# First version of the fused DLRM tower: gathers, split-float32r bilinear interactions and a three-layer MLP, hand-synchronised across five engines

A Trainium2 kernel in raw Bass, reviewed for correctness before it was run.

## The reference

~~~python
import numpy as np
import jax
import jax.numpy as jnp
def _softmax(x, axis=-1):
    return jax.nn.softmax(x, axis=axis)
def _gelu(x):
    return jax.nn.gelu(x, approximate=True)
def _silu(x):
    return jax.nn.silu(x)
def _sigmoid(x):
    return jax.nn.sigmoid(x)
def _layernorm(x, axis=-1, eps=1e-05):
    m = jnp.mean(x, axis=axis, keepdims=True)
    v = jnp.var(x, axis=axis, keepdims=True)
    return (x - m) / jnp.sqrt(v + eps)
def _scatter_add(tgt, idx, src, axis=0):
    return tgt.at[idx].add(src)
def _segment_sum(src, seg, n):
    return jax.ops.segment_sum(src, seg, n)
kernel_name = 'mk_dlrm_tower_d1_rec_r8_9e22c7'
def setup_inputs(seed: int=0):
    np.random.seed(seed)
    _w = jnp.asarray
    def _rec_inputs():
        import jax
        import jax.numpy as jnp
        _tk = jax.random.key(seed)
        dense_ctx = jax.random.normal(jax.random.fold_in(_tk, 190), (2048, 16), jnp.float32)
        ids = jnp.stack([jax.random.randint(jax.random.fold_in(_tk, 200 + f), (2048,), 0, v, jnp.int32) for f, v in enumerate([1250, 1250, 12500, 1250, 1250, 12500, 1000, 12500, 1250, 12500, 1250, 125000, 12500, 125000, 1250, 12500, 125000, 125000, 12500, 125000, 1250, 1250, 12500, 1000, 12500, 125000, 1000, 12500, 1250, 12500, 1000, 1250, 1000, 12500, 1000, 1000, 1250, 12500, 1250, 1000])], axis=1)
        tbl_0 = 0.05 * jax.random.normal(jax.random.fold_in(_tk, 500 + 0), (1250, 32), jnp.float32)
        tbl_1 = 0.05 * jax.random.normal(jax.random.fold_in(_tk, 500 + 1), (1250, 32), jnp.float32)
        tbl_2 = 0.05 * jax.random.normal(jax.random.fold_in(_tk, 500 + 2), (12500, 32), jnp.float32)
        tbl_3 = 0.05 * jax.random.normal(jax.random.fold_in(_tk, 500 + 3), (1250, 32), jnp.float32)
        tbl_4 = 0.05 * jax.random.normal(jax.random.fold_in(_tk, 500 + 4), (1250, 32), jnp.float32)
        tbl_5 = 0.05 * jax.random.normal(jax.random.fold_in(_tk, 500 + 5), (12500, 32), jnp.float32)
        tbl_6 = 0.05 * jax.random.normal(jax.random.fold_in(_tk, 500 + 6), (1000, 32), jnp.float32)
        tbl_7 = 0.05 * jax.random.normal(jax.random.fold_in(_tk, 500 + 7), (12500, 32), jnp.float32)
        tbl_8 = 0.05 * jax.random.normal(jax.random.fold_in(_tk, 500 + 8), (1250, 32), jnp.float32)
        tbl_9 = 0.05 * jax.random.normal(jax.random.fold_in(_tk, 500 + 9), (12500, 32), jnp.float32)
        tbl_10 = 0.05 * jax.random.normal(jax.random.fold_in(_tk, 500 + 10), (1250, 32), jnp.float32)
        tbl_11 = 0.05 * jax.random.normal(jax.random.fold_in(_tk, 500 + 11), (125000, 32), jnp.float32)
        tbl_12 = 0.05 * jax.random.normal(jax.random.fold_in(_tk, 500 + 12), (12500, 32), jnp.float32)
        tbl_13 = 0.05 * jax.random.normal(jax.random.fold_in(_tk, 500 + 13), (125000, 32), jnp.float32)
        tbl_14 = 0.05 * jax.random.normal(jax.random.fold_in(_tk, 500 + 14), (1250, 32), jnp.float32)
        tbl_15 = 0.05 * jax.random.normal(jax.random.fold_in(_tk, 500 + 15), (12500, 32), jnp.float32)
        tbl_16 = 0.05 * jax.random.normal(jax.random.fold_in(_tk, 500 + 16), (125000, 32), jnp.float32)
        tbl_17 = 0.05 * jax.random.normal(jax.random.fold_in(_tk, 500 + 17), (125000, 32), jnp.float32)
        tbl_18 = 0.05 * jax.random.normal(jax.random.fold_in(_tk, 500 + 18), (12500, 32), jnp.float32)
        tbl_19 = 0.05 * jax.random.normal(jax.random.fold_in(_tk, 500 + 19), (125000, 32), jnp.float32)
        tbl_20 = 0.05 * jax.random.normal(jax.random.fold_in(_tk, 500 + 20), (1250, 32), jnp.float32)
        tbl_21 = 0.05 * jax.random.normal(jax.random.fold_in(_tk, 500 + 21), (1250, 32), jnp.float32)
        tbl_22 = 0.05 * jax.random.normal(jax.random.fold_in(_tk, 500 + 22), (12500, 32), jnp.float32)
        tbl_23 = 0.05 * jax.random.normal(jax.random.fold_in(_tk, 500 + 23), (1000, 32), jnp.float32)
        tbl_24 = 0.05 * jax.random.normal(jax.random.fold_in(_tk, 500 + 24), (12500, 32), jnp.float32)
        tbl_25 = 0.05 * jax.random.normal(jax.random.fold_in(_tk, 500 + 25), (125000, 32), jnp.float32)
        tbl_26 = 0.05 * jax.random.normal(jax.random.fold_in(_tk, 500 + 26), (1000, 32), jnp.float32)
        tbl_27 = 0.05 * jax.random.normal(jax.random.fold_in(_tk, 500 + 27), (12500, 32), jnp.float32)
        tbl_28 = 0.05 * jax.random.normal(jax.random.fold_in(_tk, 500 + 28), (1250, 32), jnp.float32)
        tbl_29 = 0.05 * jax.random.normal(jax.random.fold_in(_tk, 500 + 29), (12500, 32), jnp.float32)
        tbl_30 = 0.05 * jax.random.normal(jax.random.fold_in(_tk, 500 + 30), (1000, 32), jnp.float32)
        tbl_31 = 0.05 * jax.random.normal(jax.random.fold_in(_tk, 500 + 31), (1250, 32), jnp.float32)
        tbl_32 = 0.05 * jax.random.normal(jax.random.fold_in(_tk, 500 + 32), (1000, 32), jnp.float32)
        tbl_33 = 0.05 * jax.random.normal(jax.random.fold_in(_tk, 500 + 33), (12500, 32), jnp.float32)
        tbl_34 = 0.05 * jax.random.normal(jax.random.fold_in(_tk, 500 + 34), (1000, 32), jnp.float32)
        tbl_35 = 0.05 * jax.random.normal(jax.random.fold_in(_tk, 500 + 35), (1000, 32), jnp.float32)
        tbl_36 = 0.05 * jax.random.normal(jax.random.fold_in(_tk, 500 + 36), (1250, 32), jnp.float32)
        tbl_37 = 0.05 * jax.random.normal(jax.random.fold_in(_tk, 500 + 37), (12500, 32), jnp.float32)
        tbl_38 = 0.05 * jax.random.normal(jax.random.fold_in(_tk, 500 + 38), (1250, 32), jnp.float32)
        tbl_39 = 0.05 * jax.random.normal(jax.random.fold_in(_tk, 500 + 39), (1000, 32), jnp.float32)
        _rk = jax.random.fold_in(_tk, 7)
        W_top1 = 0.0354441 * jax.random.normal(jax.random.fold_in(_tk, 801), (796, 512), jnp.float32)
        W_top2 = 0.0441942 * jax.random.normal(jax.random.fold_in(_tk, 802), (512, 256), jnp.float32)
        W_top3 = 0.0625 * jax.random.normal(jax.random.fold_in(_tk, 803), (256, 1), jnp.float32)
        b_top1 = jnp.zeros((512,), jnp.float32)
        b_top2 = jnp.zeros((256,), jnp.float32)
        return (dense_ctx, ids, tbl_0, tbl_1, tbl_2, tbl_3, tbl_4, tbl_5, tbl_6, tbl_7, tbl_8, tbl_9, tbl_10, tbl_11, tbl_12, tbl_13, tbl_14, tbl_15, tbl_16, tbl_17, tbl_18, tbl_19, tbl_20, tbl_21, tbl_22, tbl_23, tbl_24, tbl_25, tbl_26, tbl_27, tbl_28, tbl_29, tbl_30, tbl_31, tbl_32, tbl_33, tbl_34, tbl_35, tbl_36, tbl_37, tbl_38, tbl_39, W_top1, b_top1, W_top2, b_top2, W_top3)
    dense_ctx, ids, tbl_0, tbl_1, tbl_2, tbl_3, tbl_4, tbl_5, tbl_6, tbl_7, tbl_8, tbl_9, tbl_10, tbl_11, tbl_12, tbl_13, tbl_14, tbl_15, tbl_16, tbl_17, tbl_18, tbl_19, tbl_20, tbl_21, tbl_22, tbl_23, tbl_24, tbl_25, tbl_26, tbl_27, tbl_28, tbl_29, tbl_30, tbl_31, tbl_32, tbl_33, tbl_34, tbl_35, tbl_36, tbl_37, tbl_38, tbl_39, W_top1, b_top1, W_top2, b_top2, W_top3 = _rec_inputs()
    def _L0_rec_setup():
        import jax, jax.numpy as jnp
        import numpy as np
        NUM_FIELDS = 40
        _I_IDX, _J_IDX = np.triu_indices(NUM_FIELDS, k=1)
        key = jax.random.key(seed)
        k1, k2 = jax.random.split(key)
        batch, num_fields, embed_dim = (1024, NUM_FIELDS, 32)
        num_interactions = num_fields * (num_fields - 1) // 2
        embeddings = jax.random.normal(k1, (batch, num_fields, embed_dim), dtype=jnp.float32)
        W = jax.random.normal(k2, (num_interactions, embed_dim, embed_dim), dtype=jnp.float32)
        return {'embeddings': embeddings, 'W': W}
    _L0_rec_all = _L0_rec_setup()
    _L0_rec_in = {k: v for k, v in _L0_rec_all.items() if k in ('W',)}
    del _L0_rec_all
    return {'dense_ctx': dense_ctx, 'ids': ids, 'tbl_0': tbl_0, 'tbl_1': tbl_1, 'tbl_2': tbl_2, 'tbl_3': tbl_3, 'tbl_4': tbl_4, 'tbl_5': tbl_5, 'tbl_6': tbl_6, 'tbl_7': tbl_7, 'tbl_8': tbl_8, 'tbl_9': tbl_9, 'tbl_10': tbl_10, 'tbl_11': tbl_11, 'tbl_12': tbl_12, 'tbl_13': tbl_13, 'tbl_14': tbl_14, 'tbl_15': tbl_15, 'tbl_16': tbl_16, 'tbl_17': tbl_17, 'tbl_18': tbl_18, 'tbl_19': tbl_19, 'tbl_20': tbl_20, 'tbl_21': tbl_21, 'tbl_22': tbl_22, 'tbl_23': tbl_23, 'tbl_24': tbl_24, 'tbl_25': tbl_25, 'tbl_26': tbl_26, 'tbl_27': tbl_27, 'tbl_28': tbl_28, 'tbl_29': tbl_29, 'tbl_30': tbl_30, 'tbl_31': tbl_31, 'tbl_32': tbl_32, 'tbl_33': tbl_33, 'tbl_34': tbl_34, 'tbl_35': tbl_35, 'tbl_36': tbl_36, 'tbl_37': tbl_37, 'tbl_38': tbl_38, 'tbl_39': tbl_39, 'W_top1': W_top1, 'b_top1': b_top1, 'W_top2': W_top2, 'b_top2': b_top2, 'W_top3': W_top3, 'L0_rec_W': _L0_rec_in['W']}
def reference(dense_ctx, ids, tbl_0, tbl_1, tbl_2, tbl_3, tbl_4, tbl_5, tbl_6, tbl_7, tbl_8, tbl_9, tbl_10, tbl_11, tbl_12, tbl_13, tbl_14, tbl_15, tbl_16, tbl_17, tbl_18, tbl_19, tbl_20, tbl_21, tbl_22, tbl_23, tbl_24, tbl_25, tbl_26, tbl_27, tbl_28, tbl_29, tbl_30, tbl_31, tbl_32, tbl_33, tbl_34, tbl_35, tbl_36, tbl_37, tbl_38, tbl_39, W_top1, b_top1, W_top2, b_top2, W_top3, L0_rec_W):
    import jax
    import jax.numpy as jnp
    def _L0_rec_ref(embeddings, W):
        import jax, jax.numpy as jnp
        import numpy as np
        NUM_FIELDS = 40
        _I_IDX, _J_IDX = np.triu_indices(NUM_FIELDS, k=1)
        vi = embeddings[:, _I_IDX, :]
        vj = embeddings[:, _J_IDX, :]
        return jnp.einsum('bke,kef,bkf->bk', vi, W, vj)
    e = jnp.stack([tbl_0[ids[:, 0]], tbl_1[ids[:, 1]], tbl_2[ids[:, 2]], tbl_3[ids[:, 3]], tbl_4[ids[:, 4]], tbl_5[ids[:, 5]], tbl_6[ids[:, 6]], tbl_7[ids[:, 7]], tbl_8[ids[:, 8]], tbl_9[ids[:, 9]], tbl_10[ids[:, 10]], tbl_11[ids[:, 11]], tbl_12[ids[:, 12]], tbl_13[ids[:, 13]], tbl_14[ids[:, 14]], tbl_15[ids[:, 15]], tbl_16[ids[:, 16]], tbl_17[ids[:, 17]], tbl_18[ids[:, 18]], tbl_19[ids[:, 19]], tbl_20[ids[:, 20]], tbl_21[ids[:, 21]], tbl_22[ids[:, 22]], tbl_23[ids[:, 23]], tbl_24[ids[:, 24]], tbl_25[ids[:, 25]], tbl_26[ids[:, 26]], tbl_27[ids[:, 27]], tbl_28[ids[:, 28]], tbl_29[ids[:, 29]], tbl_30[ids[:, 30]], tbl_31[ids[:, 31]], tbl_32[ids[:, 32]], tbl_33[ids[:, 33]], tbl_34[ids[:, 34]], tbl_35[ids[:, 35]], tbl_36[ids[:, 36]], tbl_37[ids[:, 37]], tbl_38[ids[:, 38]], tbl_39[ids[:, 39]]], axis=1)
    z = _L0_rec_ref(e, L0_rec_W)
    z = z.reshape(z.shape[0], -1)
    h = jnp.concatenate([z, dense_ctx], axis=1)
    h = jnp.maximum(h @ W_top1 + b_top1, 0.0)
    h = jnp.maximum(h @ W_top2 + b_top2, 0.0)
    y = h @ W_top3
    return y
_drawn_inputs = setup_inputs
def setup_inputs(seed=0):
    import zlib
    import numpy as np
    out = dict(_drawn_inputs(seed))
    spreads = {'b_top1': (0.0, 0.1), 'b_top2': (0.0, 0.1)}
    factors = {}
    for name, (base, spread) in spreads.items():
        noise = np.random.default_rng([zlib.crc32(name.encode()), seed]).standard_normal(out[name].shape)
        drawn = base * np.exp(spread * noise) if base else spread * noise
        out[name] = jnp.asarray(drawn.astype(out[name].dtype))
    for name, factor in factors.items():
        out[name] = (out[name] * factor).astype(out[name].dtype)
    return out
~~~

## The kernel

A first version; none has passed the check yet.

The kernel processes the batch in eight chunks of 256. For each chunk it gathers forty embedding fields, transposes them on the tensor engine, and forms all 780 bilinear interactions as float32r matmuls whose operands are split into a high and a low part to keep fp32 accuracy. The vector engine multiplies by the other field, a staircase matmul sums over partitions, and the last part of the first top layer and the other two top layers of one chunk run inside the next chunk's interaction loop. A static schedule (`QUADS`, `PREP`, `splits_at`, `pieces_at`) places every step, and counting semaphores tie the engines together.

~~~python
from contextlib import ExitStack
import concourse.bass as bass
from concourse import mybir
F32 = mybir.dt.float32
F32R = mybir.dt.float32r
I32 = mybir.dt.int32
ALU = mybir.AluOpType
ACT = mybir.ActivationFunctionType
P = 128
BATCH, FIELDS, EMB = 2048, 40, 32
DENSE = 16
H1, H2 = 512, 256
CHUNK = 256
TILES = CHUNK // P
CHUNKS = BATCH // CHUNK
GROUP = 8
GROUPS = FIELDS // GROUP
LO = P // GROUP
HI = EMB // LO
SOURCES = FIELDS // 2
ORDER = [1, 0] + list(range(2, SOURCES))
QUADS = [(n, m, t, 2 * m % GROUP == 0 and t == 2 * m // GROUP)
         for n, m in enumerate(ORDER) for t in range(2 * m // GROUP + 1)]
NQ = len(QUADS)
START = [min(q for q, x in enumerate(QUADS) if x[0] == n) for n in range(SOURCES)]
END = [max(q for q, x in enumerate(QUADS) if x[0] == n) for n in range(SOURCES)]
G_START = [START[GROUP // 2 * g] for g in range(GROUPS)]
G_LAST = [max(q for q, x in enumerate(QUADS) if x[2] == g) for g in range(GROUPS)]
BLOCKS = [(q, s, h) for q, x in enumerate(QUADS) for s in range(2) if s or not x[3] for h in range(HI)]
BLOCK_AT = {b: n for n, b in enumerate(BLOCKS)}
NB = len(BLOCKS)
PIECE = 8
PIECES = -(-NB // PIECE)
ZQ = P // GROUP
Z_TILES = -(-NQ // ZQ)
Z_END = [min(ZQ * (k + 1), NQ) for k in range(Z_TILES)]
DENSE_ROW = GROUP * (NQ % ZQ)
O1, O2 = H1 // P, H2 // P
LAG = 3
T1_AT = 3
T2_AT = 8
T3_AT = 17
assert NQ % 6 == 0 and DENSE_ROW % 32 == 0 and DENSE_ROW + DENSE <= P and DENSE_ROW
def field_prep():
    prep = []
    for n in range(SOURCES):
        back = START[n - 1] if n else START[-1] - NQ
        if n % (GROUP // 2) == 0:
            prep.append((START[n] - 3, "V", n // (GROUP // 2)))
            prep.append((START[n] - 2, "E", n))
        else:
            prep.append((max(back, START[n] - 3), "E", n))
    return prep
PREP = field_prep()
def prep_at(pos):
    for place, (p, kind, i) in enumerate(PREP):
        if p == pos:
            yield 0, kind, i, place
        if p + NQ == pos:
            yield 1, kind, i, place
def splits_at(pos):
    for g in range(GROUPS):
        if G_START[g] - 4 == pos:
            yield 0, g
        if G_START[g] - 4 + NQ == pos:
            yield 1, g
def pieces_at(pos):
    def upto(p):
        last = min(p + 4, NQ - 1)
        return BLOCK_AT[(last, 1, HI - 1)] // PIECE + 1
    return range(upto(pos - 1) if pos else 0, upto(pos))
def build(nc, ids, tables, w, dense, w1, b1, w2, b2, w3, ident, staircase, out):
    with ExitStack() as ctx:
        def sb(name, shape, dt=F32):
            return ctx.enter_context(nc.sbuf_tensor(name, shape, dt))
        def psum(name, shape):
            return ctx.enter_context(nc.psum_tensor(name, shape, F32))
        def sem(name):
            return ctx.enter_context(nc.semaphore(name))
        w_sb = sb("w_sb", [P, NB, P])
        stage = sb("stage", [P, 2, PIECE * P])
        ids_all = sb("ids_all", [P, CHUNKS * TILES * FIELDS], I32)
        ids_now = sb("ids_now", [P, TILES, FIELDS], I32)
        raw = sb("raw", [P, TILES, FIELDS, EMB])
        hl = sb("hl", [P, 2, TILES, GROUP, 2, EMB])
        et = sb("et", [P, 2, 2, CHUNK])
        v = sb("v", [P, GROUPS, HI, CHUNK])
        prod = sb("prod", [P, 2, 2, HI, CHUNK])
        s_sb = sb("s_sb", [P, 3, 2, CHUNK])
        zt = sb("zt", [P, 2, 2, CHUNK])
        w1_sb = sb("w1_sb", [P, Z_TILES, 2, H1])
        w2_sb = sb("w2_sb", [P, O1, H2])
        w3_sb = sb("w3_sb", [P, O2])
        b1_sb = sb("b1_sb", [P, O1])
        b2_sb = sb("b2_sb", [P, O2])
        h1_sb = sb("h1_sb", [P, O1, CHUNK])
        h2_sb = sb("h2_sb", [P, O2, CHUNK])
        y_sb = sb("y_sb", [1, CHUNK])
        id_sb = sb("id_sb", [P, P])
        stair = sb("stair", [P, 2 * P - GROUP])
        a_ps = psum("a_ps", [P, 2, 2, HI, CHUNK])
        z_ps = psum("z_ps", [P, 2, CHUNK])
        t_ps = psum("t_ps", [P, 2, CHUNK])
        h_ps = psum("h_ps", [P, O1, CHUNK])
        const_in = sem("const_in")
        ids_in = sem("ids_in")
        top_in = sem("top_in")
        w_in = [sem(f"w_in{i}") for i in range(2)]
        ids_copied = sem("ids_copied")
        gathered = [sem(f"gathered{g}") for g in range(GROUPS)]
        w_rounded = sem("w_rounded")
        w_ready = sem("w_ready")
        h_split = sem("h_split")
        l_split = sem("l_split")
        v_transposed = sem("v_transposed")
        e_transposed = sem("e_transposed")
        v_ready = sem("v_ready")
        e_ready = sem("e_ready")
        a_ready = sem("a_ready")
        multiplied = sem("multiplied")
        s_ready = sem("s_ready")
        summed = sem("summed")
        z_ready = sem("z_ready")
        dense_in = sem("dense_in")
        top1_done = sem("top1_done")
        h1_ready = sem("h1_ready")
        top2_done = sem("top2_done")
        h2_ready = sem("h2_ready")
        top3_done = sem("top3_done")
        y_ready = sem("y_ready")
        y_out = sem("y_out")
        def chunks(eng, body, tail):
            body(0, True, False)
            with eng.Fori(1, CHUNKS - 1) as c:
                body(c, False, False)
            body(CHUNKS - 1, False, True)
            tail(CHUNKS)
        block = ctx.enter_context(nc.Block())
        @block.sync
        def _(sp):
            sp.dma_start(ids_all[:], ids).then_inc(ids_in, 16)
            for p in range(PIECES):
                if p >= 2:
                    sp.wait_ge(w_ready, p - 1)
                n = min(PIECE, NB - p * PIECE) * P
                for copy in range(4):
                    sp.dma_start(stage[32 * copy:32 * copy + 32, p % 2, 0:n],
                                 w[:, p * PIECE * P:p * PIECE * P + n]).then_inc(w_in[p % 2], 16)
            def dense_of(c):
                sp.wait_ge(top1_done, c * Z_TILES + 2)
                sp.dma_start(zt[DENSE_ROW:DENSE_ROW + DENSE, 1, 0, :],
                             dense[:, bass.ds(c * CHUNK, CHUNK)]).then_inc(dense_in, 16)
            def result_of(c):
                sp.wait_ge(y_ready, c + 1)
                sp.dma_start(out[:, bass.ds(c * CHUNK, CHUNK)], y_sb[:]).then_inc(y_out, 16)
            dense_of(0)
            with sp.Fori(1, CHUNKS) as c:
                result_of(c - 1)
                dense_of(c)
            result_of(CHUNKS - 1)
            sp.wait_ge(y_out, 16 * CHUNKS)
        @block.gpsimd
        def _(pool):
            def body(c, first):
                if not first:
                    for g in range(GROUPS):
                        pool.wait_ge(gathered[g], 16 * TILES * GROUP * c)
                nc.gpsimd.tensor_copy(ids_now[:].rearrange("p t f -> p (t f)"),
                                      ids_all[:, bass.ds(c * TILES * FIELDS, TILES * FIELDS)]).then_inc(ids_copied, 1)
                pool.wait_ge(ids_copied, c + 1)
                for g in range(GROUPS):
                    if not first:
                        pool.wait_ge(l_split, GROUPS * (c - 1) + g + 1)
                        pool.wait_ge(v_transposed, GROUPS * (c - 1) + g + 1)
                    for t in range(TILES):
                        for f in range(GROUP * g, GROUP * g + GROUP):
                            pool.indirect_dma_start(
                                out=raw[:, t, f, :], out_offset=None, in_=tables[f],
                                in_offset=bass.IndirectOffsetOnAxis(ap=ids_now[:, t, f:f + 1], axis=0),
                            ).then_inc(gathered[g], 16)
            pool.wait_ge(ids_in, 16)
            body(0, True)
            with pool.Fori(1, CHUNKS) as c:
                body(c, False)
        @block.tensor
        def _(pe):
            mm = nc.tensor.matmul
            def transposes(c, kind, i, place, first):
                if not (first and place == 0):
                    k = PREP[place - 1][1]
                    idx = PREP[place - 1][2]
                    cc = c if place else c - 1
                    if k == "V":
                        pe.wait_ge(v_ready, GROUPS * cc + idx + 1)
                    else:
                        pe.wait_ge(e_ready, SOURCES * cc + idx + 1)
                if kind == "V":
                    pe.wait_ge(gathered[i], 16 * TILES * GROUP * (c + 1))
                    for h in range(HI):
                        for t in range(TILES):
                            fields = raw[:, t, GROUP * i:GROUP * i + GROUP, :].rearrange("p f e -> p (f e)")
                            last = nc.tensor.transpose(
                                t_ps[:, h, P * t:P * t + P],
                                fields[:, h::HI], id_sb[:])
                    last.then_inc(v_transposed, 1)
                else:
                    g = ORDER[i] * 2 // GROUP
                    pe.wait_ge(l_split, GROUPS * c + g + 1)
                    j = 2 * ORDER[i] % GROUP
                    for t in range(TILES):
                        pair = hl[:, g % 2, t, j:j + 2].rearrange("p j s e -> p (j s e)")
                        last = nc.tensor.transpose(t_ps[:, 0, P * t:P * t + P], pair, id_sb[:])
                    last.then_inc(e_transposed, 1)
            def a_of(c, q, first):
                n, m, t, half = QUADS[q]
                if not (first and q < 2):
                    pe.wait_ge(multiplied, NQ * c + q - 1)
                if q == START[n]:
                    pe.wait_ge(e_ready, SOURCES * c + n + 1)
                if first:
                    pe.wait_ge(w_ready, BLOCK_AT[(q, 1, HI - 1)] // PIECE + 1)
                for s in range(half, 2):
                    for h in range(HI):
                        last = mm(a_ps[:, q % 2, s, h, :],
                                  w_sb[:, BLOCK_AT[(q, s, h)], :].bitcast(F32R),
                                  et[:, n % 2, s, :].bitcast(F32R), start=True, stop=True)
                last.then_inc(a_ready, 1)
            def sum_of(c, q, first):
                half = int(QUADS[q][3])
                pe.wait_ge(s_ready, NQ * c + q + 1)
                k = q // ZQ
                if q % ZQ == 0 and not (first and k == 0):
                    pe.wait_ge(z_ready, Z_TILES * c + k)
                at = P - GROUP - GROUP * (q % ZQ)
                mm(z_ps[:, half:2, :], stair[:, at:at + P], s_sb[:, q % 3, half:2, :],
                   start=q % ZQ == 0, stop=q + 1 == Z_END[k], skip_group_check=True).then_inc(summed, 1)
            def top1(c, k, unit, first):
                s, o = divmod(unit, O1)
                if unit == 0:
                    pe.wait_ge(z_ready, Z_TILES * c + k + 1)
                    if k == 0:
                        if first:
                            pe.wait_ge(top_in, 16 * 5)
                        else:
                            pe.wait_ge(y_ready, c)
                    if k == Z_TILES - 1:
                        pe.wait_ge(dense_in, 16 * (c + 1))
                rows = P if k < Z_TILES - 1 else DENSE_ROW if s else DENSE_ROW + DENSE
                last = mm(h_ps[:, o, :], w1_sb[0:rows, k, s, P * o:P * o + P], zt[0:rows, k % 2, s, :],
                          start=k == 0 and s == 0 and o % 2 == 0, stop=k == Z_TILES - 1 and s == 1,
                          skip_group_check=True)
                if unit == 2 * O1 - 1:
                    last.then_inc(top1_done, 1)
            def top2(c, unit):
                o, k = divmod(unit, O1)
                if unit == 0:
                    pe.wait_ge(h1_ready, O1 * (c + 1))
                last = mm(h_ps[:, o, :], w2_sb[:, k, P * o:P * o + P], h1_sb[:, k, :],
                          start=k == 0, stop=k == O1 - 1)
                if k == O1 - 1:
                    last.then_inc(top2_done, 1)
            def top3(c):
                pe.wait_ge(h2_ready, O2 * (c + 1))
                for k in range(O2):
                    last = mm(h_ps[0:1, 2, :], w3_sb[:, k:k + 1], h2_sb[:, k, :], start=k == 0, stop=k == O2 - 1)
                last.then_inc(top3_done, 1)
            def rest(c, pos, first):
                if pos < LAG:
                    sum_of(c - 1, NQ + pos - LAG, False)
                for unit in range(2 * O1):
                    if pos == T1_AT + unit // 2:
                        top1(c - 1, Z_TILES - 1, unit, False)
                if T2_AT <= pos < T2_AT + O1 * O2:
                    top2(c - 1, pos - T2_AT)
                if pos == T3_AT:
                    top3(c - 1)
            def body(c, first, final):
                if first:
                    for p, kind, i in PREP:
                        if p < 0:
                            transposes(0, kind, i, PREP.index((p, kind, i)), True)
                for pos in range(NQ):
                    for ahead, kind, i, place in prep_at(pos):
                        if not (ahead and final):
                            transposes(c + ahead, kind, i, place, False)
                    a_of(c, pos, first)
                    if not first:
                        rest(c, pos, first)
                    if pos >= LAG:
                        sum_of(c, pos - LAG, first)
                    for k in range(Z_TILES - 1):
                        unit = pos - (Z_END[k] + T1_AT)
                        if 0 <= unit < 2 * O1:
                            top1(c, k, unit, first)
            def tail(c):
                for pos in range(T3_AT + 1):
                    rest(c, pos, False)
            pe.wait_ge(const_in, 32)
            chunks(pe, body, tail)
        @block.scalar
        def _(act):
            copy = nc.scalar.activation
            def split_hi(c, g, first):
                act.wait_ge(gathered[g], 16 * TILES * GROUP * (c + 1))
                n = GROUP // 2 * (g - 1) if g >= 2 else 0
                if g >= 2:
                    act.wait_ge(e_transposed, SOURCES * c + n)
                elif not first:
                    act.wait_ge(e_transposed, SOURCES * c if g == 0 else SOURCES * c - GROUP // 2)
                copy(hl[:, g % 2, :, :, 0, :].bitcast(F32R), raw[:, :, GROUP * g:GROUP * g + GROUP, :],
                     ACT.Copy).then_inc(h_split, 1)
            def evacuate(c, kind, i, first):
                if kind == "V":
                    act.wait_ge(v_transposed, GROUPS * c + i + 1)
                    if not first:
                        act.wait_ge(multiplied, NQ * (c - 1) + G_LAST[i] + 1)
                    copy(v[:, i], t_ps[:], ACT.Copy).then_inc(v_ready, 1)
                else:
                    act.wait_ge(e_transposed, SOURCES * c + i + 1)
                    if i >= 2:
                        act.wait_ge(a_ready, NQ * c + END[i - 2] + 1)
                    elif not first:
                        act.wait_ge(a_ready, NQ * (c - 1) + END[SOURCES + i - 2] + 1)
                    for s in range(2):
                        for half in range(2):
                            last = copy(et[64 * half:64 * half + 64, i % 2, s, :].bitcast(F32R),
                                        t_ps[64 * s:64 * s + 64, 0, :], ACT.Copy)
                    last.then_inc(e_ready, 1)
            def z_of(c, k, first):
                act.wait_ge(summed, NQ * c + Z_END[k])
                if not (first and k < 2):
                    act.wait_ge(top1_done, Z_TILES * c + k - 1)
                rows = P if k < Z_TILES - 1 else DENSE_ROW
                copy(zt[0:rows, k % 2], z_ps[0:rows], ACT.Copy).then_inc(z_ready, 1)
            def rest(c, pos):
                if pos == LAG - 1:
                    z_of(c - 1, Z_TILES - 1, False)
                if pos == T2_AT - 1:
                    act.wait_ge(top1_done, Z_TILES * c)
                    for o in range(O1):
                        copy(h1_sb[:, o, :], h_ps[:, o, :], ACT.Relu, bias=b1_sb[:, o:o + 1]).then_inc(h1_ready, 1)
                if pos == T3_AT - 1:
                    act.wait_ge(top2_done, O2 * c)
                    for o in range(O2):
                        copy(h2_sb[:, o, :], h_ps[:, o, :], ACT.Relu, bias=b2_sb[:, o:o + 1]).then_inc(h2_ready, 1)
                if pos == T3_AT:
                    act.wait_ge(top3_done, c)
                    result(c)
            def result(c):
                if not isinstance(c, int) or c > 1:
                    act.wait_ge(y_out, 16 * (c - 1))
                copy(y_sb[:], h_ps[0:1, 2, :], ACT.Copy).then_inc(y_ready, 1)
            def body(c, first, final):
                if first:
                    split_hi(0, 0, True)
                    for p, kind, i in PREP:
                        if p < 0:
                            evacuate(0, kind, i, True)
                for pos in range(NQ):
                    if first:
                        for p in pieces_at(pos):
                            act.wait_ge(w_in[p % 2], 64 * (p // 2 + 1))
                            n = min(PIECE, NB - p * PIECE)
                            copy(w_sb[:, PIECE * p:PIECE * p + n, :].bitcast(F32R),
                                 stage[:, p % 2, 0:n * P].rearrange("p (n c) -> p n c", c=P),
                                 ACT.Copy).then_inc(w_rounded, 1)
                    for ahead, g in splits_at(pos):
                        if not (ahead and final):
                            split_hi(c + ahead, g, first and not ahead)
                    for ahead, kind, i, _ in prep_at(pos):
                        if not (ahead and final):
                            evacuate(c + ahead, kind, i, first and not ahead)
                    if not first:
                        rest(c, pos)
                    for k in range(Z_TILES - 1):
                        if pos == Z_END[k] - 1 + LAG:
                            z_of(c, k, first)
            def tail(c):
                for pos in range(T3_AT + 1):
                    rest(c, pos)
            act.dma_start(id_sb[:], ident).then_inc(const_in, 16)
            act.dma_start(stair[:], staircase).then_inc(const_in, 16)
            act.dma_start(b1_sb[:], b1).then_inc(top_in, 16)
            act.dma_start(b2_sb[:], b2).then_inc(top_in, 16)
            act.dma_start(w3_sb[:], w3).then_inc(top_in, 16)
            act.dma_start(w2_sb[:], w2).then_inc(top_in, 16)
            act.dma_start(w1_sb[:], w1).then_inc(top_in, 16)
            chunks(act, body, tail)
        @block.vector
        def _(dve):
            tt = nc.vector.tensor_tensor
            def split_lo(c, g):
                dve.wait_ge(h_split, GROUPS * c + g + 1)
                tt(hl[:, g % 2, :, :, 1, :].bitcast(F32R), raw[:, :, GROUP * g:GROUP * g + GROUP, :],
                   hl[:, g % 2, :, :, 0, :], ALU.subtract).then_inc(l_split, 1)
            def multiply(c, q):
                n, m, t, half = QUADS[q]
                dve.wait_ge(a_ready, NQ * c + q + 1)
                if q == min(i for i, x in enumerate(QUADS) if x[2] == t):
                    dve.wait_ge(v_ready, GROUPS * c + t + 1)
                k = 2 - half
                tt(prod[:, q % 2, half:2].rearrange("p s h b -> p s (h b)"),
                   a_ps[:, q % 2, half:2].rearrange("p s h b -> p s (h b)"),
                   v[:, t].rearrange("p h b -> p (h b)").unsqueeze(1).broadcast_to([P, k, HI * CHUNK]),
                   ALU.mult).then_inc(multiplied, 1)
            def add(c, q, first):
                half = int(QUADS[q][3])
                dve.wait_ge(multiplied, NQ * c + q + 1)
                if not (first and q < 3):
                    dve.wait_ge(summed, NQ * c + q - 2)
                tt(s_sb[:, q % 3, half:2], prod[:, q % 2, half:2, 0, :], prod[:, q % 2, half:2, 1, :],
                   ALU.add).then_inc(s_ready, 1)
            def body(c, first, final):
                if first:
                    split_lo(0, 0)
                for pos in range(NQ):
                    if first:
                        for p in pieces_at(pos):
                            dve.wait_ge(w_rounded, p + 1)
                            n = min(PIECE, NB - p * PIECE)
                            lo = w_sb[P // 2:P, PIECE * p:PIECE * p + n, :]
                            tt(lo.bitcast(F32R),
                               stage[P // 2:P, p % 2, 0:n * P].rearrange("p (n c) -> p n c", c=P),
                               lo, ALU.subtract).then_inc(w_ready, 1)
                    for ahead, g in splits_at(pos):
                        if not (ahead and final):
                            split_lo(c + ahead, g)
                    multiply(c, pos)
                    if pos:
                        add(c, pos - 1, first)
                    elif not first:
                        add(c - 1, NQ - 1, False)
            def tail(c):
                add(c - 1, NQ - 1, False)
            chunks(dve, body, tail)
def kernel(**inputs):
    import numpy as np
    import concourse.bacc as bacc
    from concourse.bass_utils import run_bass_kernel_spmd
    nc = bacc.Bacc("TRN2", target_bir_lowering=False, num_devices=1)
    arrays = {}
    def given(name, a):
        arrays[name] = np.ascontiguousarray(a)
        return nc.dram_tensor(name, a.shape, mybir.dt.from_np(a.dtype), kind="ExternalInput").ap()
    i_of, j_of = np.triu_indices(FIELDS, k=1)
    pair = -np.ones((FIELDS, FIELDS), np.int64)
    pair[i_of, j_of] = np.arange(len(i_of))
    ids = np.asarray(inputs["ids"]).reshape(CHUNKS * TILES, P, FIELDS).transpose(1, 0, 2).reshape(P, -1)
    w_in = np.asarray(inputs["L0_rec_W"])
    w = np.zeros((EMB, NB, GROUP, LO), w_in.dtype)
    w1_in = np.asarray(inputs["W_top1"])
    w1 = np.zeros((P, Z_TILES, 2, H1), w1_in.dtype)
    for (q, s, h), n in BLOCK_AT.items():
        _, m, t, _ = QUADS[q]
        for u in range(GROUP):
            k = pair[GROUP * t + u, 2 * m + s] if GROUP * t + u < 2 * m + s else -1
            if k >= 0:
                w[:, n, u, :] = w_in[k, h::HI, :].T
                w1[GROUP * (q % ZQ) + u, q // ZQ, s] = w1_in[k]
    w1[DENSE_ROW:DENSE_ROW + DENSE, Z_TILES - 1, 0] = w1_in[len(i_of):]
    stair = np.zeros((P, 2 * P - GROUP), np.float32)
    stair[np.arange(P), P - GROUP + np.arange(P) // LO] = 1
    args = [
        given("ids_d", ids),
        [given(f"tbl_{f}_d", np.asarray(inputs[f"tbl_{f}"])) for f in range(FIELDS)],
        given("w_d", w.reshape(EMB, -1)),
        given("dense_d", np.asarray(inputs["dense_ctx"]).T),
        given("w_top1_d", w1),
        given("b_top1_d", np.asarray(inputs["b_top1"]).reshape(O1, P).T),
        given("w_top2_d", np.asarray(inputs["W_top2"]).reshape(O1, P, H2).transpose(1, 0, 2)),
        given("b_top2_d", np.asarray(inputs["b_top2"]).reshape(O2, P).T),
        given("w_top3_d", np.asarray(inputs["W_top3"]).reshape(O2, P).T),
        given("ident_d", np.eye(P, dtype=np.float32)),
        given("stair_d", stair),
    ]
    y = nc.dram_tensor("y_d", (1, BATCH), F32, kind="ExternalOutput").ap()
    build(nc, *args, y)
    r = run_bass_kernel_spmd(nc, [arrays], core_ids=[0])
    return r.results[0]["y_d"].reshape(BATCH, 1)
~~~

## The check

The check is the build for the chip, then a run in the instruction-level simulator with its race detector on. The run must end, and the outputs must be finite and agree with the reference within bounds. The ways it can end:

A. it passes
B. a data race: two accesses to the same memory (SBUF, PSUM or DRAM) that nothing orders, a PSUM bank conflict among them
C. a semaphore race: a wait that different increments can meet, or an increment or clear that is not ordered with a wait and can change what the wait sees
D. deadlock or hang: instructions wait on each other for ever, whether the build finds the cycle, the simulator stops, or the run times out
E. NaN or inf turns up in an output or on the way
F. wrong values: finite, but they differ from the reference by more than the check allows
G. a read of memory that was never written or still holds another tile's data, or an access out of bounds
H. the build refuses the kernel: no space, an operand or instruction that the hardware rules do not allow, or a check of the builder such as low-precision accumulation
I. the chip stops the program with an error

## The review, before the run

**Transpose buffer `t_ps`, the riskiest part.** It is one bank, written by PE for every "V" and "E" preparation and emptied by ACT. Its guard is `k = PREP[place - 1][1]`, which waits for the previous entry of the list. That is right only if list order equals issue order, and issue order comes from positions through `prep_at(pos)`.

The starts are START[0..4] = 0, 1, 2, 3, 4, since sources 0–3 have one quad each. `field_prep` therefore gives, in list order:
- place 0: (-3, V, 0)
- place 1: (-2, E, 0)
- place 2: (0, E, 1)
- place 3: (1, E, 2)
- place 4: (2, E, 3), from `max(back, START[n] - 3)` = max(2, 0)
- place 5: (1, V, 1), from START[4] - 3
- place 6: (2, E, 4)

The list is not sorted: place 5 has an earlier position than place 4. At position 1 PE issues E2 and then V1. V1's guard looks at PREP[4] = E3 and runs `pe.wait_ge(e_ready, SOURCES * cc + idx + 1)`, that is `e_ready >= 4`, in chunk 0.

By then PE has transposed only E0, E1 and E2, so ACT can raise `e_ready` to 3 at most. E3's transposes sit at position 2, later in the same PE stream. ACT evacuates E2 and then blocks on `v_transposed >= 2` for V1. DVE blocks on `a_ready >= 2`, because `a_of(0, 1)` follows the stuck wait. Pool gets through group 0 of chunk 1 and stops at `l_split`/`v_transposed >= 2` for group 1. Nothing else increments `e_ready`, so the cycle is closed. Later entries are in position order; this is the only inversion.

**Reached before that point**
- Gathers: `ids_now` is copied after `ids_in`, and Pool waits on `ids_copied`. Each `gathered[g]` wait is a full total of 256·(c+1). The next chunk's gathers wait for `l_split` and `v_transposed`, so `raw` is free.
- Weights: each piece has four DMAs and the wait is the full 64. Stage slot p%2 is refilled only after `w_ready >= p-1`, which follows both the ACT and the DVE read.
- `hl`: ACT writes high, DVE writes low after `h_split`, PE reads after `l_split`.
- `et`: the E2 evacuation waits for `a_ready >= 1`, and `a_of(0, 0)` has run.
- `a_ps`: DVE reads after `a_ready`. The second half-bank matmul clears written-bits, not data.

**Not reached, but checked**
- z tiles start at q = 0, 16, 32, 48. The half quads are 1, 5, 14, 27, 44, so every start covers both halves.
- `s_sb` has three slots, guarded by `summed`. `v` is guarded by `multiplied` through `G_LAST`.
- The dense rows 96–111 are written after `top1_done >= 4c+2`, and k = 3 waits on `dense_in`.
- `h_ps`: h1, top2, top3 and y are chained. The next chunk's first top1 waits for `y_ready`.
- `prod` slot reuse relies on DVE program order for its write-after-read; not reached.

**Space and build.** NB = 230, so `w_sb` takes 117,760 bytes per partition, and the total is about 209,300. The Trainium skill's SBUF page gives roughly 208 KiB (212,992) usable, so it fits narrowly. PSUM is 4+1+1+2 = 8 banks, exactly full. Both float32r operands are written through float32r views, and the tensor-tensor inputs start in the same quadrant.

**Numerics.** Weight rows are hi, hi, lo, lo against `et` rows hi, lo, hi, lo, which gives all four products. The `h::HI` layouts of `v` and the weights agree.

**Least trust:** the `PREP[place - 1]` guard at V1, position 1 of chunk 0.

A 2%, B 2%, C 1%, D 89%, E 0.5%, F 1%, G 0.5%, H 3.5%, I 0.5%

Forecast: D

## The result

The version deadlocked.

~~~text
DeadlockException: Deadlock detected!
simulate(): machine quiescent with 14 timeline(s) still parked — deadlock:
  core 0 I-2859: parked on SemWait { wait: SyncWait { sync_type: semaphore, id: 115, ant_name: Some("v_transposed"), wait_mode: sem_ge_imm, wait_value: Some(2), wait_reg: None }, receive_overhead_ns: 8 }
  core 0 I-2861: parked on DeviceAcquire { device: Engine { engine: Activation, component: WAIT_STAGE }, role: OTHER, parts: DeviceParts { mask: 65535, mode: 0 } }
  core 0 I-3559: parked on SemWait { wait: SyncWait { sync_type: semaphore, id: 119, ant_name: Some("a_ready"), wait_mode: sem_ge_imm, wait_value: Some(2), wait_reg: None }, receive_overhead_ns: 7 }
  core 0 I-3561: parked on DeviceAcquire { device: Engine { engine: DVE, component: WAIT_STAGE }, role: OTHER, parts: DeviceParts { mask: 65535, mode: 0 } }
  core 0 I-3563: parked on DeviceAcquire { device: Engine { engine: DVE, component: WAIT_STAGE }, role: OTHER, parts: DeviceParts { mask: 65535, mode: 0 } }
  core 0 I-3565: parked on DeviceAcquire { device: Engine { engine: DVE, component: WAIT_STAGE }, role: OTHER, parts: DeviceParts { mask: 65535, mode: 0 } }
  core 0 I-3567: parked on DeviceAcquire { device: Engine { engine: DVE, component: WAIT_STAGE }, role: OTHER, parts: DeviceParts { mask: 65535, mode: 0 } }
  core 0 I-3569: parked on DeviceAcquire { device: Engine { engine: DVE, component: WAIT_STAGE }, role: OTHER, parts: DeviceParts { mask: 65535, mode: 0 } }
  core 0 I-3571: parked on DeviceAcquire { device: Engine { engine: DVE, component: WAIT_STAGE }, role: OTHER, parts: DeviceParts { mask: 65535, mode: 0 } }
  core 0 I-3573: parked on DeviceAcquire { device: Engine { engine: DVE, component: WAIT_STAGE }, role: OTHER, parts: DeviceParts { mask: 65535, mode: 0 } }
  core 0 I-3575: parked on DeviceAcquire { device: Engine { engine: DVE, component: WAIT_STAGE }, role: OTHER, parts: DeviceParts { mask: 65535, mode: 0 } }
  core 0 I-556: parked on SemWait { wait: SyncWait { sync_type: semaphore, id: 115, ant_name: Some("v_transposed"), wait_mode: sem_ge_reg, wait_value: None, wait_reg: Some("Pool_tmp_551") }, receive_overhead_ns: 8 }
  core 0 I-77: parked on SemWait { wait: SyncWait { sync_type: semaphore, id: 112, ant_name: Some("w_ready"), wait_mode: sem_ge_imm, wait_value: Some(4), wait_reg: None }, receive_overhead_ns: 0 }
  core 0 I-788: parked on SemWait { wait: SyncWait { sync_type: semaphore, id: 118, ant_name: Some("e_ready"), wait_mode: sem_ge_imm, wait_value: Some(4), wait_reg: None }, receive_overhead_ns: 12 }
  Core 0: PE waits for ACT, ACT waits for PE.
[cut]
~~~

## The repair

A later version passed the same check. Against the failing version:

~~~diff
--- before.py
+++ after.py
@@ -50,7 +50,7 @@
             prep.append((START[n] - 2, "E", n))
         else:
             prep.append((max(back, START[n] - 3), "E", n))
-    return prep
+    return sorted(prep, key=lambda x: x[0])
 PREP = field_prep()
 def prep_at(pos):
     for place, (p, kind, i) in enumerate(PREP):
@@ -85,8 +85,8 @@
         hl = sb("hl", [P, 2, TILES, GROUP, 2, EMB])
         et = sb("et", [P, 2, 2, CHUNK])
         v = sb("v", [P, GROUPS, HI, CHUNK])
-        prod = sb("prod", [P, 2, 2, HI, CHUNK])
-        s_sb = sb("s_sb", [P, 3, 2, CHUNK])
+        prod = sb("prod", [P, 3, 2, HI, CHUNK])
+        s_sb = sb("s_sb", [P, 2, 2, CHUNK])
         zt = sb("zt", [P, 2, 2, CHUNK])
         w1_sb = sb("w1_sb", [P, Z_TILES, 2, H1])
         w2_sb = sb("w2_sb", [P, O1, H2])
@@ -107,6 +107,7 @@
         top_in = sem("top_in")
         w_in = [sem(f"w_in{i}") for i in range(2)]
         ids_copied = sem("ids_copied")
+        rows_free = sem("rows_free")
         gathered = [sem(f"gathered{g}") for g in range(GROUPS)]
         w_rounded = sem("w_rounded")
         w_ready = sem("w_ready")
@@ -172,6 +173,7 @@
                     if not first:
                         pool.wait_ge(l_split, GROUPS * (c - 1) + g + 1)
                         pool.wait_ge(v_transposed, GROUPS * (c - 1) + g + 1)
+                    pool.sem_inc(rows_free, 1)
                     for t in range(TILES):
                         for f in range(GROUP * g, GROUP * g + GROUP):
                             pool.indirect_dma_start(
@@ -232,7 +234,7 @@
                 if q % ZQ == 0 and not (first and k == 0):
                     pe.wait_ge(z_ready, Z_TILES * c + k)
                 at = P - GROUP - GROUP * (q % ZQ)
-                mm(z_ps[:, half:2, :], stair[:, at:at + P], s_sb[:, q % 3, half:2, :],
+                mm(z_ps[:, half:2, :], stair[:, at:at + P], s_sb[:, q % 2, half:2, :],
                    start=q % ZQ == 0, stop=q + 1 == Z_END[k], skip_group_check=True).then_inc(summed, 1)
             def top1(c, k, unit, first):
                 s, o = divmod(unit, O1)
@@ -393,22 +395,24 @@
                 dve.wait_ge(h_split, GROUPS * c + g + 1)
                 tt(hl[:, g % 2, :, :, 1, :].bitcast(F32R), raw[:, :, GROUP * g:GROUP * g + GROUP, :],
                    hl[:, g % 2, :, :, 0, :], ALU.subtract).then_inc(l_split, 1)
-            def multiply(c, q):
+            def multiply(c, q, first):
                 n, m, t, half = QUADS[q]
+                if not (first and q < 3):
+                    dve.wait_ge(s_ready, NQ * c + q - 2)
                 dve.wait_ge(a_ready, NQ * c + q + 1)
                 if q == min(i for i, x in enumerate(QUADS) if x[2] == t):
                     dve.wait_ge(v_ready, GROUPS * c + t + 1)
                 k = 2 - half
-                tt(prod[:, q % 2, half:2].rearrange("p s h b -> p s (h b)"),
+                tt(prod[:, q % 3, half:2].rearrange("p s h b -> p s (h b)"),
                    a_ps[:, q % 2, half:2].rearrange("p s h b -> p s (h b)"),
                    v[:, t].rearrange("p h b -> p (h b)").unsqueeze(1).broadcast_to([P, k, HI * CHUNK]),
                    ALU.mult).then_inc(multiplied, 1)
             def add(c, q, first):
                 half = int(QUADS[q][3])
                 dve.wait_ge(multiplied, NQ * c + q + 1)
-                if not (first and q < 3):
-                    dve.wait_ge(summed, NQ * c + q - 2)
-                tt(s_sb[:, q % 3, half:2], prod[:, q % 2, half:2, 0, :], prod[:, q % 2, half:2, 1, :],
+                if not (first and q < 2):
+                    dve.wait_ge(summed, NQ * c + q - 1)
+                tt(s_sb[:, q % 2, half:2], prod[:, q % 3, half:2, 0, :], prod[:, q % 3, half:2, 1, :],
                    ALU.add).then_inc(s_ready, 1)
             def body(c, first, final):
                 if first:
@@ -425,7 +429,7 @@
                     for ahead, g in splits_at(pos):
                         if not (ahead and final):
                             split_lo(c + ahead, g)
-                    multiply(c, pos)
+                    multiply(c, pos, first)
                     if pos:
                         add(c, pos - 1, first)
                     elif not first:
~~~

## Which parts matter

Each of these was run through the same check:

- the repair without its part at lines 175 to 175 (from `for t in range(TILES):`) of the failing version: passed the check
- only the part of the repair at lines 53 to 53 (from `return prep`) of the failing version: failed with a data race ("RaceCondition: Single-core race (core 0) / WRITE(prod) without proper synchronization with prior op READ(prod) which is DVE instruction #8, but this WRITE is only synchronized with DVE instructions through #6. / Prior Instruction I-3561 : DVE TensorTensor wait:S[multiplied]>=1 out=[dt.float32@s_sb_set:[[1536, 128], [1, 512]]] in=[dt.float32@prod_set:[[2048, 128], [512, 2], [1, 256]], dt.float32@prod_set+256:[[2048, 128], [512, 2], [1, 256]]] op=AluOpType.add  update:S[s_ready]++1")
- only the part of the repair at lines 88 to 110 (from `prod = sb("prod", [P, 2, 2, HI, CHUNK])`) of the failing version: was refused by the build ("IndexError: index 2 for dimension 1 is out of range [0, 2) for [128, 2, 2, 256]. Note bass does not support negative indexing. /   line 300, in _: chunks(pe, body, tail) /   line 134, in chunks: body(0, True, False)")
- only the part of the repair at lines 402 to 402 (from `tt(prod[:, q % 2, half:2].rearrange("p s h b -> p s (h b)"),`) of the failing version: was refused by the build ("IndexError: index 2 for dimension 1 is out of range [0, 2) for [128, 2, 2, 2, 256]. Note bass does not support negative indexing. /   line 435, in _: chunks(dve, body, tail) /   line 133, in chunks: body(0, True, False)")
- the repair without its part at lines 235 to 398 (from `mm(z_ps[:, half:2, :], stair[:, at:at + P], s_sb[:, q % 3, half:2, :],`) of the failing version: was refused by the build ("IndexError: index 2 for dimension 1 is out of range [0, 2) for [128, 2, 2, 256]. Note bass does not support negative indexing. /   line 301, in _: chunks(pe, body, tail) /   line 134, in chunks: body(0, True, False)")
- the repair without its part at lines 402 to 402 (from `tt(prod[:, q % 2, half:2].rearrange("p s h b -> p s (h b)"),`) of the failing version: read memory that it had not written, or went out of bounds ("RuntimeError: Attempt to read data for sbuf tensor prod (id: 14) accessed memory that's uninitialized")

## Why

**The fault.** `transposes` protects the single bank `t_ps` with `k = PREP[place - 1][1]` and `idx = PREP[place - 1][2]`. It waits until the previous list entry has been evacuated. The order of issue, however, comes from the positions in `prep_at(pos)`. The two agree only if `PREP` is in position order, and `field_prep` ends with a bare `return prep`.

START[0..5] is 0, 1, 2, 3, 4, 6. That gives place 3 = (1, E, 2), place 4 = (2, E, 3), place 5 = (1, V, 1) and place 6 = (2, E, 4). E3 comes from `max(back, START[n] - 3)` = max(2, 0), and V1 from START[4] - 3 = 1. V1 is listed after E3 but issued before it.

**Order of events in chunk 0.**
- PE code order at position 1 is: E2's transposes, V1's guard `pe.wait_ge(e_ready, SOURCES * cc + idx + 1)` = 4, V1's transposes, `a_of(0, 1)`. E3's transposes come at position 2.
- ACT code order at position 1 is: evacuate E2, which raises `e_ready` to 3, then wait `v_transposed >= 2` for V1. E3's evacuation, which would make `e_ready` 4, comes at position 2.

PE stands before the increment that ACT needs, and ACT stands before the increment that PE needs. The tool shows both: I-788 on `e_ready` 4 and I-2859 on `v_transposed` 2, with "PE waits for ACT, ACT waits for PE."

**The other parked waits follow.**
- DVE's I-3559 wants `a_ready` 2, which `a_of(0, 1)` would give.
- Pool's I-556 waits on `v_transposed` through a register. Counting the code, it is group 1 of the first looped trip, value 2.
- SP's I-77 wants `w_ready` 4. `pieces_at(0)` covers pieces 0 to 2 and position 1 adds none, so `w_ready` stops at 3 while SP tries to load piece 5.

**What removes the hang.** `return sorted(prep, key=lambda x: x[0])`. The sort is stable, so V1 becomes place 4 behind E2 and its guard becomes `e_ready >= 3`. E3's guard becomes `v_ready >= 2`. Each entry now waits for the one truly issued before it. This is a cure. With this line alone the run got past the hang and failed elsewhere.

**A second fault, hidden by the first.** With only the sort, the checker reported a race on `prod`. DVE issues multiply(0), multiply(1), add(0), multiply(2). With `q % 2`, multiply(2) writes the slot that add(0) reads. Its only ordering is `a_ready >= 3`, and PE issued that quad after `multiplied >= 1`. That covers multiply(0) and not add(0).

Counting DVE operations in chunk 0 (`split_lo`, three weight pieces, `split_lo`, then the multiplies) makes multiply(0) #6 and add(0) #8, as the message says. The repair waits for `s_ready` at `NQ * c + q - 2` before multiply(q), which is exactly add(q-3), the last reader of slot `q % 3`. That is real ordering.

**The rest of the repair.** Cutting `s_sb` to two slots with `summed` at `q - 1` goes with the larger `prod`. By the declared shapes, three slots of both would take 213,312 bytes per partition, against the 212,992 (208 KiB) that the review took as usable. That variant was not run. `pool.sem_inc(rows_free, 1)` has nothing to do with either fault, since the repair passed without it.

The index errors and the uninitialised read arise from applying one half of the slot change without the other. The index errors come at the build and say nothing about the hang.

**Not settled.** Whether the third `prod` slot is needed at all. Two slots with a wait for `s_ready` at `NQ * c + q - 1`, plus the sort, should also order the reuse; not run.

## On a chip

The hang would occur on a chip as well: by the code, PE and ACT each wait for an increment that lies behind the other's wait, and the Trainium skill's page "Debugging Trainium Hangs" lists unsatisfiable semaphore waits as a cause of kernel hangs. Whether the `prod` write-after-read would corrupt data on silicon is not shown, because the skill's Vector engine page reports only same-engine reads after writes as stale.

## The review in hindsight

The forecast and the cause were right. The deciding step was to list `PREP` with real positions and set it beside the issue order: "V1's guard looks at PREP[4] = E3". The predicted waits, `e_ready >= 4`, `v_transposed >= 2` and `a_ready >= 2`, all appear in the tool's list. SP's wait on `w_ready` was left out of the list of stuck engines, though this changes nothing.

There is one real flaw. "`prod` slot reuse relies on DVE program order for its write-after-read; not reached" stands in a list of checked items. It names the very weakness that failed once the sort was in, but does not call it a fault. Tracing multiply(2) back would have shown it: `a_ready >= 3` rests on `multiplied >= 1`, which says nothing of add(0), and no wait on `s_ready` existed in the vector block. The other rotating buffers have such a wait, for example `s_sb` through `summed`.

## What to carry to other kernels

When a guard names its predecessor by list index while the work is issued by position, print both orders with real numbers; one inversion is enough to make an engine wait for an instruction later in its own stream. For every rotating buffer, name the last reader of the slot and find the wait that covers that reader, on the same engine too: the checker here did not accept program order on the vector engine for a write after a read. After finding a deadlock, keep tracing past it, since it can hide faults that would come later in the run.
